# A change to a kernel

A Trainium2 kernel in raw Bass. Each change is traced through the code before it is run; then its result is given, and at the end why.

## The inputs

From the reference program:

~~~python
kernel_name = 'mk_seq_postln_d2_jaxref_r8_61a16f'
~~~

The reference program's inputs, by name, type and shape:

~~~text
L0_attn_hidden_states: float32 [4, 1024, 128]
L0_attn_Wq: float32 [128, 128]
L0_attn_Wk: float32 [128, 128]
L0_attn_Wv: float32 [128, 128]
L0_attn_conv_q: float32 [128, 4]
L0_attn_conv_k: float32 [128, 4]
L0_attn_conv_v: float32 [128, 4]
L0_attn_Wb: float32 [4, 128]
L0_attn_Wmix: float32 [4, 128]
L0_attn_norm_w: float32 [32]
L0_attn_Wo: float32 [128, 128]
L0_ffn_router_w: float32 [8, 128]
L0_ffn_w1: float32 [8, 256, 128]
L0_ffn_w2: float32 [8, 128, 256]
L1_attn_a_param: float32 [128]
L1_attn_w_in: float32 [8, 16, 16]
L1_attn_w_a: float32 [8, 16, 16]
L1_ffn_w1_w: float32 [512, 128]
L1_ffn_w1_s: float32 [512]
L1_ffn_w2_w: float32 [512, 128]
L1_ffn_w2_s: float32 [512]
L1_ffn_h1_w: float32 [512, 512]
L1_ffn_h1_s: float32 [512]
L1_ffn_h2_w: float32 [512, 512]
L1_ffn_h2_s: float32 [512]
L1_ffn_w3_w: float32 [128, 512]
L1_ffn_w3_s: float32 [128]
~~~

## The kernel

This version passes the check below. Parts that the changes do not touch are left out, as marked.

~~~python
from contextlib import ExitStack
import numpy as np
import concourse.bass as bass
import concourse.mybir as mybir
from concourse.alu_op_type import AluOpType as ALU
F32 = mybir.dt.float32
F32R = mybir.dt.float32r
U32 = mybir.dt.uint32
ACT = mybir.ActivationFunctionType
AX = mybir.AxisListType
B, L, D = 4, 1024, 128
NH, DK, C = 4, 32, 32
TOK = 128
NT = L // TOK
W = B * TOK
CN = TOK // C
CT = B * CN
NC = NT * CT
TAPS = 4
HALO = TAPS - 1
E, HID = 8, 256
HC = HID // 128
FF = 512
FC = FF // 128
LN_EPS, RMS_EPS, L2_EPS = 1e-5, 1e-5, 1e-6
WF = 2 * FF + 2 * FC * FF + FC * 128
WM = 2 * E * HID
WCH = WF // NT
SK, SQ, SV, SATT, SKT, SVT = range(6)
NPACK = 6
C_ID, C_MEAN, C_HEAD, C_CAUSAL, C_EYE, C_SEL = 0, 128, 256, 384, 416, 448
N_CONST = C_SEL + E
V_S1, V_S2, V_HS1, V_HS2, V_S3, V_NORM, V_AP = 0, 4, 8, 12, 16, 17, 18
V_EPS, V_L2E, N_VEC = 19, 20, 21
def build(nc, io):
    ctx = ExitStack()
    with ctx:
        top = [(nc.sbuf_base + 63) // 64 * 64]
        def cols(shape):
            n = 4
            for d in shape[1:]:
                n *= d
            return (n + 31) // 32 * 32
        def over(name, shape, dt, at):
            return nc.alloc_sbuf_tensor_at(name, shape, dt, offset=at)
        def sb(name, shape, dt=F32):
            at = top[0]
            top[0] += cols(shape)
            return over(name, shape, dt, at)
        def ps(name):
            return ctx.enter_context(nc.psum_tensor(name, [128, 512], F32))
        def sem(name):
            return ctx.enter_context(nc.semaphore(name))
# ... lines 54 to 75 left out
        a1, a2, a3, a4, a5, oT = (sb(n, [128, W]) for n in ("a1", "a2", "a3", "a4", "a5", "oT"))
        temps = top[0]
        m1, m2, m3, m4 = (sb(n, [128, W]) for n in ("m1", "m2", "m3", "m4"))
# ... lines 79 to 90 left out
        fah = sb("fah", [128, FC, W], F32R); fal = sb("fal", [128, FC, W], F32R)
        at_fb = top[0]
        fbh = sb("fbh", [128, FC, W], F32R); fbl = sb("fbl", [128, FC, W], F32R)
        at_wm = top[0]
        wmh = sb("wmh", [128, WM], F32R); wml = sb("wml", [128, WM], F32R)
        wfh = sb("wfh", [128, WF], F32R); wfl = sb("wfl", [128, WF], F32R)
# ... lines 97 to 110 left out
        bank = [ps(f"bank{i}") for i in range(8)]
        t1, t2, t3, t4, t5 = a1, a2, a3, a4, a5
        O_G, O_U, O_H1, O_H2, O_W3 = 0, FF, 2 * FF, 2 * FF + FC * FF, 2 * FF + 2 * FC * FF
        O_UP, O_DN = 0, E * HID
# ... lines 115 to 126 left out
        S = {n: sem(n) for n in names}
# ... lines 128 to 130 left out
        START = """beta_proj qkv_proj qkv_act sq_done ss_done rs_ln rs_act kq_done qn_done gram_done bt_ready beta_tmp
# ... lines 132 to 135 left out
        def after(name, n):
            return S[name], n + (1 if name in START else 0)
        block = ctx.enter_context(nc.Block())
        V, A, P, G = nc.vector, nc.scalar, nc.tensor, nc.gpsimd
        def rep(ap, axis, n):
            shape = list(ap.shape)
            shape[axis] = n
            return ap.broadcast_to(shape)
        def heads(n):
            return rep(cst[:, C_HEAD:C_HEAD + 128].rearrange("p (o h c) -> p o h c", o=1, h=NH), 1, n)
        def f32(ap):
            return ap.bitcast(F32)
        def by_seq(ap):
            return ap.rearrange("p (b n) -> p b n", b=B)
        LN_EXP = "natural_log_exp_and_others"
        def by_chunk(ap):
            return ap.rearrange("p (c i) -> p c i", c=CT)
        def schedule(eng, dense, tails):
            dense(None, 0, None)
            tails(None, None, 0, None)
            dense(0, 1, None)
            tails(None, 0, 1, None)
            dense(1, 2, None)
            tails(0, 1, 2, None)
            dense(2, 3, 0)
            with eng.Fori(2, NT - 2) as t:
                tails(t - 1, t, t + 1, t - 2)
                dense(t + 1, t + 2, t - 1)
            tails(NT - 3, NT - 2, NT - 1, NT - 4)
            dense(NT - 1, None, NT - 3)
            tails(NT - 2, NT - 1, None, NT - 3)
            dense(None, None, NT - 2)
            tails(NT - 1, None, None, NT - 2)
            dense(None, None, NT - 1)
            tails(None, None, None, NT - 1)
        @block.sync
        def _(sp):
            def load_x(t):
                sp.dma_start(xt[:, :, :], io["xh"][:, bass.ds(t * B, B), :]).then_inc(S["x_in"], 16)
            def load_tile(t):
                sp.wait_ge(*after("y1", t))
                load_x(t)
                sp.wait_ge(*after("o_ready", t))
                sp.dma_start(pk[:, :, 1:, :], io["pack"][:, bass.ds(t * CT, CT), :, :]).then_inc(S["pk_loaded"], 16)
                sp.dma_start(tb[:, :, :, :].rearrange("p b n c -> p (b n) c"),
                             io["tt"][:, bass.ds(t * CT, CT), :]).then_inc(S["tb_in"], 16)
            def store_out(t):
                sp.wait_ge(*after("x4", t + 1))
                sp.dma_start(io["out"][:, bass.ds(t * W, W)], f1[:, :]).then_inc(S["out_stored"], 16)
            sp.dma_start(cst[:, :], io["cst"]).then_inc(S["cst_in"], 16)
            sp.dma_start(wqkv[:, :, :], io["wqkv"]).then_inc(S["conv_in"], 16)
            sp.dma_start(conv[:, :, :, :], io["conv"]).then_inc(S["conv_in"], 16)
            sp.dma_start(vec[:, :], io["vec"]).then_inc(S["w_in"], 16)
            sp.dma_start(wsm[:, :, :], io["wsm"]).then_inc(S["w_in"], 16)
            sp.dma_start(wr[:, :], io["wr"]).then_inc(S["fw_in"], 16)
            sp.dma_start(iota[:, :], io["iota"]).then_inc(S["fw_in"], 16)
            load_x(0)
            with sp.Fori(0, NT) as t:
                sp.wait_ge(*after("ws_lo", t))
                sp.dma_start(ws[:, :], io["wf"][:, bass.ds(t * WCH, WCH)]).then_inc(S["ws_in"], 16)
                sp.wait_ge(*after("beta_proj", t + 1))
                sp.wait_ge(S["xt_ready"], t + 1)
                sp.dma_start(xt[:, :, :], io["xh"][:, bass.ds((t + 1) * B, B), :]).then_inc(S["x_in"], 16)
                sp.wait_ge(*after("gram_read", 2 * t + 2))
                sp.dma_start(io["pack"][:, bass.ds(t * CT, CT), :, :], pk[:, :, 1:, :]).then_inc(S["pk_stored"], 16)
            sp.wait_ge(*after("qkv_proj", 3 * NT))
            sp.dma_start(stg[:, :], io["wm"]).then_inc(S["wm_in"], 16)
            sp.wait_ge(S["tt_read"], 8)
            sp.dma_start(io["tt"], kkc[:, :, :]).then_inc(S["tt_stored"], 16)
            sp.wait_ge(S["tt_stored"], 16)
            sp.wait_ge(*after("pk_stored", 16 * NT))
            def dense(m, a, f):
                pass
            def tails(f, m, a, l):
                if a is not None and (not isinstance(a, int) or a < NT - 1):
                    load_tile(a + 1)
                if l is not None:
                    store_out(l)
            load_tile(0)
            schedule(sp, dense, tails)
            sp.wait_ge(*after("out_stored", 16 * NT))
        @block.tensor
        def _(pe):
            def mm(out, lhsT, rhs, start=True, stop=True, skip=False):
                return P.matmul(out, lhsT, rhs, start=start, stop=stop, skip_group_check=skip)
            def mm3(out, wh, wl, xh, xl, start=True, stop=True):
                mm(out, wh, xl, start=start, stop=False)
                mm(out, wl, xh, start=False, stop=False)
                return mm(out, wh, xh, start=False, stop=stop)
            def flat(ap):
                return ap.rearrange("p h c -> p (h c)")
            def project(t):
                pe.wait_ge(S["x_in"], 16 * t + 16)
                pe.wait_ge(*after("bt_ready", t))
                mm(by_seq(bank[3][:, :]), wsm[:, 0, :], xv).then_inc(S["beta_proj"], 1)
                pe.wait_ge(S["xt_ready"], t + 1)
                for m in range(3):
                    pe.wait_ge(*after("qkv_act", 3 * t + m))
                    for k in range(TAPS):
                        i = mm3(by_seq(bank[m][:, :]), wtaph[:, m, k, :], wtapl[:, m, k, :],
                                xth[:, :, k:k + TOK], xtl[:, :, k:k + TOK], start=k == 0, stop=k == TAPS - 1)
                    i.then_inc(S["qkv_proj"], 1)
            def squares(t):
                for m in range(2):
                    pe.wait_ge(*after("sq_done", 2 * t + m + 1))
                    pe.wait_ge(*after("rs_ln", 2 * t))
                    mm(bank[4 + m][:, :], head_w, [t1, t2][m][:, :]).then_inc(S["ss_done"], 1)
            def gram(t):
                for g in range(2):
                    pe.wait_ge(*after("qn_done", t + 1))
                    pe.wait_ge(*after("kexp_done", 2 * t + g + 1))
                    pe.wait_ge(*after("gram_read", 2 * t))
                    for c in range(8):
                        i = mm(bank[6 + g][:, c * 64:(c + 1) * 64], flat(spread[:, c, :, :]),
                               flat(pk[:, g * 8 + c, SK:SQ + 1, :]))
                    i.then_inc(S["gram_done"], 1)
# ... lines 252 to 280 left out
            pe.wait_ge(*after("ws_lo", NT))
            def mean_product(n, t, src, bk):
                pe.wait_ge(*after("y" + n, t + 1))
                mm(bank[bk][:, :], mean_w, src[:, :]).then_inc(S["mu" + n], 1)
            def var_product(n, t, src, bk):
                pe.wait_ge(S["sq" + n], t + 1)
                mm(bank[bk][:, :], mean_w, src[:, :]).then_inc(S["var" + n], 1)
            def delta_wu(t, n):
                pe.wait_ge(S["texp_ready"], CN * t + n + 1)
                pe.wait_ge(S["pk_loaded"], 16 * t + 16)
                pe.wait_ge(*after("wu_ready", CN * t + n))
                for b in range(B):
                    i = mm(bank[0][:, b * 64:(b + 1) * 64], flat(texp[:, n % 2, b, :, :]),
                           flat(pk[:, b * CN + n, SKT:SVT + 1, :]))
                i.then_inc(S["m2_done"], 1)
            def delta_attn(t, n):
                k = CN * t + n
                pe.wait_ge(*after("wu_ready", k + 1))
                pe.wait_ge(*after("qp_step", 2 * k))
                for b in range(B):
                    i = mm(bank[1][:, b * 64:(b + 1) * 64], flat(spread[:, 2 * b, :, :]),
                           flat(pk[:, b * CN + n, SATT:SKT + 1, :]))
                i.then_inc(S["m4_done"], 1)
                pe.wait_ge(*after("o_copied", k))
                for b in range(B):
                    mm(bank[2][:, b * 64:(b + 1) * 64], flat(spread[:, 2 * b + 1, :, :]),
                       flat(pk[:, b * CN + n, SATT:SKT + 1, :]), start=b == 0, stop=False, skip=True)
            def delta_state(t, n):
                k = CN * t + n
                pe.wait_ge(*after("qp_step", 2 * k + 2))
                pe.wait_ge(*after("s_ready", k))
                for b in range(B):
                    i = mm(bank[2][:, b * 64:(b + 1) * 64], flat(sexp[:, b, :, :]),
                           flat(qpc[:, b, :, :]), start=False, stop=b == B - 1, skip=True)
                i.then_inc(S["os_done"], 1)
            def up(t, e):
                pe.wait_ge(*after("x1", t + 1))
                for c in range(HC):
                    pe.wait_ge(*after("gelu_done", 3 * (E * t + e) - 1 + c if e else 3 * E * t))
                    o = O_UP + e * HID + c * 128
                    mm3(bank[4 + c][:, :], wmh[:, o:o + 128], wml[:, o:o + 128], x1h[:, :], x1l[:, :])\
                        .then_inc(S["up_done"], 1)
            def gate_rows(t, e):
                pe.wait_ge(*after("gt_ready", t + 1))
                pe.wait_ge(*after("gb_ready", E * t + e))
                mm(bank[7][:, :], sel[0:40, e:e + 1].broadcast_to([40, 128]), gtT[0:40, :]).then_inc(S["gbp_done"], 1)
            def down(t, e):
                pe.wait_ge(*after("lo0", E * t + e + 1))
                pe.wait_ge(*after("yg_ready", E * t + e))
                for c in range(HC):
                    if c == 1:
                        pe.wait_ge(*after("lo1", E * t + e + 1))
                    o, s = O_DN + (e * HC + c) * 128, (e % 2) * HC + c
                    i = mm3(bank[6][:, :], wmh[:, o:o + 128], wml[:, o:o + 128], fbh[:, s, :], fbl[:, s, :],
                            start=c == 0, stop=c == HC - 1)
                i.then_inc(S["dn_done"], 1)
            def dense(m, a, f):
# ... lines 338 to 341 left out
                for e in range(E):
# ... lines 343 to 353 left out
                    if a is not None and e == 4:
# ... lines 355 to 357 left out
                        mm(by_seq(bank[3][:, :]), wsm[:, 1, :], xv).then_inc(S["mixl_done"], 1)
                    if m is not None and e:
                        down(m, e - 1)
                    if a is not None and e % 2 and e < E - 1:
                        delta_wu(a, e // 2 + 1)
                    if f is not None and e == E - 1:
                        if a is not None:
                            pe.wait_ge(*after("mix_act", a + 1))
                        var_product("4", f, f2, 3)
                if m is not None:
                    down(m, E - 1)
            def output_product(f):
                for c in range(FC):
                    pe.wait_ge(S["f2_ready"], FC * f + c + 1)
                    w = O_W3 + c * 128
                    i = mm3(bank[6][:, :], wfh[:, w:w + 128], wfl[:, w:w + 128], fah[:, c, :], fal[:, c, :],
                            start=c == 0, stop=c == FC - 1)
                i.then_inc(S["w3_done"], 1)
            def glu(f, c):
                o = 4 + 2 * (c % 2)
                pe.wait_ge(*after("g_act", FC * f + max(c - 1, 0)))
                g, u = O_G + c * 128, O_U + c * 128
                mm3(bank[o][:, :], wfh[:, g:g + 128], wfl[:, g:g + 128], x3h[:, :], x3l[:, :]).then_inc(S["g_done"], 1)
                pe.wait_ge(*after("glu_f", FC * f + max(c - 1, 0)))
                mm3(bank[o + 1][:, :], wfh[:, u:u + 128], wfl[:, u:u + 128], x3h[:, :], x3l[:, :]).then_inc(S["u_done"], 1)
            def hidden(f, o, base, xh, xl, ready, done):
                for c in range(FC):
                    if o == 0:
                        pe.wait_ge(*(after(ready, FC * f + c + 1)))
                    w = base + c * FF + o * 128
                    i = mm3(bank[4 + o][:, :], wfh[:, w:w + 128], wfl[:, w:w + 128], xh[:, c, :], xl[:, c, :],
                            start=c == 0, stop=c == FC - 1)
                i.then_inc(S[done], 1)
            def tails(f, m, a, l):
                if f is not None:
                    last = f + 2 if m is not None else NT
                    pe.wait_ge(*after("x3_ready", f + 1))
                    pe.wait_ge(*after("gelu_done", 3 * E * last))
                    glu(f, 0)
                if m is not None:
                    mean_product("2", m, m1, 0)
                if f is not None:
                    pe.wait_ge(*after("y4", f))
# ... lines 401 to 403 left out
                if a is not None:
                    pe.wait_ge(S["osq_done"], a + 1)
                    pe.wait_ge(*after("o_copied", CN * a + CN))
                    mm(bank[2][:, :], head_w, a2[:, :]).then_inc(S["oss_done"], 1)
                if f is not None:
                    glu(f, 2)
                if m is not None:
                    var_product("2", m, m2, 1)
                if f is not None:
                    glu(f, 3)
                    pe.wait_ge(*after("g_act", FC * f + FC - 1))
                    hidden(f, 0, O_H1, fah, fal, "fa_ready", "h1_done")
                    pe.wait_ge(*after("g_act", FC * f + FC))
                if a is not None:
                    pe.wait_ge(S["og_done"], a + 1)
                    if l is not None:
                        pe.wait_ge(*after("rs4", 2 * l + 1))
                    mm(bank[3][:, :], wsm[:, 2, :], a3[:, :]).then_inc(S["wo_done"], 1)
                if m is not None:
                    pe.wait_ge(S["x2"], m + 1)
                    mm(bank[0][:, :], wsm[:, 3, :], x2[:, :]).then_inc(S["lru_proj"], 1)
                    mm(bank[1][:, :], wsm[:, 4, :], x2[:, :]).then_inc(S["lru_proj"], 1)
                if f is not None:
                    hidden(f, 1, O_H1, fah, fal, "fa_ready", "h1_done")
                if a is not None:
                    pe.wait_ge(S["ors_done"], 2 * a + 2)
                    mean_product("1", a, a1, 2)
                if f is not None:
                    hidden(f, 2, O_H1, fah, fal, "fa_ready", "h1_done")
                if a is not None:
                    var_product("1", a, a2, 3)
                if f is not None:
                    hidden(f, 3, O_H1, fah, fal, "fa_ready", "h1_done")
                if m is not None:
                    pe.wait_ge(S["lru_t"], 2 * m + 2)
                    mean_product("3", m, m1, 0)
                if f is not None:
                    hidden(f, 0, O_H2, fbh, fbl, "fb_ready", "h2_done")
                if a is not None:
                    pe.wait_ge(*after("x1", a + 1))
                    for b in range(B):
                        i = mm(bank[2][:, b * E:(b + 1) * E], x1[:, b * TOK:(b + 1) * TOK], wr[:, :])
                    i.then_inc(S["r_done"], 1)
                if m is not None:
                    var_product("3", m, m2, 1)
                if f is not None:
                    hidden(f, 1, O_H2, fbh, fbl, "fb_ready", "h2_done")
                    hidden(f, 2, O_H2, fbh, fbl, "fb_ready", "h2_done")
                if a is not None:
                    pe.wait_ge(S["gate_ready"], a + 1)
                    for b in range(B):
                        i = mm(bank[3][0:E, b * TOK:(b + 1) * TOK], gate[:, b, :], ident)
                    i.then_inc(S["gtp_done"], 1)
                if f is not None:
                    hidden(f, 3, O_H2, fbh, fbl, "fb_ready", "h2_done")
                    pe.wait_ge(S["h2_act"], FC * f + FC)
                if m is not None:
                    pe.wait_ge(*after("d3", m + 1))
                    pe.wait_ge(*after("rs3", 2 * m + 1))
            schedule(pe, dense, tails)
        @block.scalar
        def _(act):
            eps = vec[:, V_EPS:V_EPS + 1]
            l2e = vec[:, V_L2E:V_L2E + 1]
# ... lines 468 to 472 left out
            with act.Fori(0, NT) as t:
# ... lines 474 to 485 left out
                act.wait_ge(S["ws_in"], 16 * t + 16)
                A.activation(wfh[:, bass.ds(t * WCH, WCH)], ws[:, :], ACT.Copy).then_inc(S["ws_hi"], 1)
                for m in range(2):
                    act.wait_ge(*after("ss_done", 2 * t + m + 1))
# ... lines 490 to 500 left out
            for g in range(2):
                c = slice(g * WM // 2, (g + 1) * WM // 2)
                A.activation(wmh[:, c], stg[:, c], ACT.Copy).then_inc(S["wm_hi"], 1)
            def square(n, t, src, dst):
                act.wait_ge(*after("d" + n, t + 1) if n in "134" else (S["d" + n], t + 1))
                A.activation(dst[:, :], src[:, :], ACT.Square).then_inc(S["sq" + n], 1)
            def rstd_ln(n, t, bk, dst):
                act.wait_ge(S["var" + n], t + 1)
                A.activation(dst[:, :], bank[bk][:, :], ACT.Ln, bias=eps).then_inc(S["rs" + n], 1)
            def rstd_exp(n, t, dst):
                act.wait_ge(*after("rs" + n, 2 * t + 1) if n in "34" else (S["rs" + n], 2 * t + 1))
                A.activation(dst[:, :], dst[:, :], ACT.Exp, scale=-0.5).then_inc(S["rs" + n], 1)
            def dense(m, a, f):
                for e in range(E):
                    if m is not None:
# ... lines 516 to 522 left out
                        act.wait_ge(*after("dn_done", E * m + max(e - 1, 0)))
                        A.activation(fbh[:, s, :], bank[4][:, :], ACT.Gelu).then_inc(S["gelu_done"], 1)
                        act.wait_ge(S["up_done"], HC * k + 2)
                        act.wait_ge(*after("lo1", k))
# ... lines 527 to 538 left out
            def silu(f, c):
                act.wait_ge(S["g_done"], FC * f + c + 1)
                act.wait_ge(*after("glu_f", FC * f + max(c - 1, 0)))
                A.activation(gb[:, c % 2, :], bank[4 + 2 * (c % 2)][:, :], ACT.Silu,
                             scale=vec[:, V_S1 + c:V_S1 + c + 1]).then_inc(S["g_act"], 1)
            def gelu(f, o, done, acted, v, free, n):
                act.wait_ge(S[done], FC * f + o + 1 + (1 if done in START else 0))
                act.wait_ge(*after(free, n))
                A.activation(hf[:, o % 2, :], bank[4 + o][:, :], ACT.Gelu, scale=vec[:, v + o:v + o + 1])\
                    .then_inc(S[acted], 1)
            def gelu1(f, o):
                if o < 2:
                    gelu(f, o, "h1_done", "h1_act", V_HS1, "fa_ready", FC * f + 3 + o)
                else:
                    gelu(f, o, "h1_done", "h1_act", V_HS1, "fb_ready", FC * f + o - 1)
            def gelu2(f, o):
                if o < 2:
                    gelu(f, o, "h2_done", "h2_act", V_HS2, "fb_ready", FC * f + 3 + o)
                else:
                    gelu(f, o, "h2_done", "h2_act", V_HS2, "f2_ready", FC * f + o - 1)
            def tails(f, m, a, l):
                F_, M_, A_, L_ = f is not None, m is not None, a is not None, l is not None
                if F_:
                    act.wait_ge(*after("yg_ready", E * (f + 2 if M_ else NT)))
                    silu(f, 0)
                if A_:
                    act.wait_ge(*after("o_ready", a + 1))
                    A.activation(a2[:, :], a1[:, :], ACT.Square).then_inc(S["osq_done"], 1)
                if F_:
                    silu(f, 1)
                if M_:
                    square("2", m, m1, m2)
                if F_:
                    silu(f, 2)
                    silu(f, 3)
                if A_:
                    act.wait_ge(S["oss_done"], a + 1)
                    A.activation(a5[:, :], bank[2][:, :], ACT.Ln, scale=1.0 / DK, bias=eps).then_inc(S["ors_done"], 1)
                if L_:
                    rstd_ln("4", l, 3, f3)
                if M_:
                    rstd_ln("2", m, 1, m3)
                if A_:
                    act.wait_ge(S["ors_done"], 2 * a + 1)
                    A.activation(a5[:, :], a5[:, :], ACT.Exp, scale=-0.5).then_inc(S["ors_done"], 1)
                if M_:
                    rstd_exp("2", m, m3)
                if L_:
                    rstd_exp("4", l, f3)
                if F_:
                    gelu1(f, 0)
                if M_:
                    act.wait_ge(S["x2"], m + 1)
                    act.wait_ge(S["lru_proj"], 2 * m + 1)
                    A.activation(m1[:, :], bank[0][:, :], ACT.Tanh, scale=0.5).then_inc(S["lru_t"], 1)
                    act.wait_ge(S["lru_proj"], 2 * m + 2)
                    A.activation(m2[:, :], bank[1][:, :], ACT.Tanh, scale=0.5).then_inc(S["lru_t"], 1)
                if F_:
                    gelu1(f, 1)
                if A_ or M_:
                    A.preload_act_table_set(LN_EXP)
                if M_:
                    act.wait_ge(S["lru_t"], 2 * m + 2)
                    A.activation(m4[:, :], m2[:, :], ACT.Exp, scale=spv[:, 11:12], bias=spv[:, 11:12])\
                        .then_inc(S["lru_a"], 1)
                    A.activation(m3[:, :], m2[:, :], ACT.Exp, scale=spv[:, 10:11], bias=spv[:, 10:11])\
                        .then_inc(S["lru_a"], 1)
                    act.wait_ge(S["lru_m"], m + 1)
                    A.activation(m4[:, :], m4[:, :], ACT.Ln, scale=-1.0).then_inc(S["lru_l"], 1)
                    act.wait_ge(S["lru_l"], m + 1)
                    A.activation(m4[:, :], m4[:, :], ACT.Exp, scale=0.5).then_inc(S["lru_mult"], 1)
                if A_:
                    square("1", a, a1, a2)
                    rstd_ln("1", a, 3, a4)
                    rstd_exp("1", a, a4)
                if F_:
                    gelu1(f, 2)
                    gelu1(f, 3)
                if M_:
                    square("3", m, m1, m2)
                if F_:
                    gelu2(f, 0)
                if M_:
                    A.preload_act_table_set(LN_EXP)
                    rstd_ln("3", m, 1, m3)
                    rstd_exp("3", m, m3)
                if F_:
                    gelu2(f, 1)
                if A_:
                    act.wait_ge(S["tk3"], a + 1)
                    A.activation(gw[:, :, 0], gw[:, :, 1], ACT.Tanh, scale=0.5).then_inc(S["th_done"], 1)
                if F_:
                    gelu2(f, 2)
                    gelu2(f, 3)
            schedule(act, dense, tails)
        @block.gpsimd
        def _(pool):
            for name in START:
                pool.sem_inc(S[name], 1)
            pool.wait_ge(S["cst_in"], 16)
            pool.wait_ge(S["conv_in"], 32)
            G.tensor_tensor(wtap[:, :, :, :], rep(wqkv[:, :, :].rearrange("p m (o n) -> p m o n", o=1), 2, TAPS),
                            conv[:, :, :, :], ALU.mult).then_inc(S["wtap_f"], 1)
            pool.wait_ge(S["wtap_hi"], 1)
            G.tensor_tensor(wtapl[:, :, :, :], wtap[:, :, :, :], f32(wtaph[:, :, :, :]), ALU.subtract)\
                .then_inc(S["wtap_done"], 1)
            with pool.Fori(0, NT) as t:
# ... lines 646 to 651 left out
                cs = bass.ds(t * WCH, WCH)
                G.tensor_tensor(wfl[:, cs], ws[:, :], f32(wfh[:, cs]), ALU.subtract).then_inc(S["ws_lo"], 1)
            pool.wait_ge(S["kkt_read"], 8)
            pool.wait_ge(S["tinit"], 2)
# ... lines 656 to 670 left out
            def t_spread(a, n):
                pool.wait_ge(S["tb_in"], 16 * a + 16)
                pool.wait_ge(*after("m2_done", CN * a + max(n - 1, 0)))
                G.tensor_tensor(texp[:, n % 2, :, :, :], rep(tb[:, :, n:n + 1, :], 2, NH), heads(B), ALU.mult)\
                    .then_inc(S["texp_ready"], 1)
            def dense(m, a, f):
                for e in range(E):
                    if m is not None:
                        k = E * m + e
                        pool.wait_ge(S["hi1"], k + 1)
                        s = (e % 2) * HC + 1
                        G.tensor_tensor(fbl[:, s, :], hf[:, 1, :], f32(fbh[:, s, :]), ALU.subtract)\
# ... lines 683 to 693 left out
            def tails(f, m, a, l):
                if f is not None:
                    for c in range(FC):
                        pool.wait_ge(S["glu_hi"], FC * f + c + 1)
                        G.tensor_tensor(fal[:, c, :], hf[:, c % 2, :], f32(fah[:, c, :]), ALU.subtract)\
                            .then_inc(S["fa_ready"], 1)
                    for o in range(FC):
                        pool.wait_ge(S["h1_hi"], FC * f + o + 1)
                        G.tensor_tensor(fbl[:, o, :], hf[:, o % 2, :], f32(fbh[:, o, :]), ALU.subtract)\
                            .then_inc(S["fb_ready"], 1)
                    for o in range(FC):
                        pool.wait_ge(S["h2_hi"], FC * f + o + 1)
                        G.tensor_tensor(fal[:, o, :], hf[:, o % 2, :], f32(fah[:, o, :]), ALU.subtract)\
                            .then_inc(S["f2_ready"], 1)
                if a is not None and (not isinstance(a, int) or a < NT - 1):
                    t_spread(a + 1, 0)
                    t_spread(a + 1, 1)
# ... lines 711 to 714 left out
        def _(dve):
# ... lines 716 to 724 left out
            def sp_op(i):
                i.then_inc(S["sp_step"], 1)
                n_sp[0] += 1
                dve.wait_ge(S["sp_step"], n_sp[0])
# ... lines 729 to 745 left out
            def split_x(t):
                dve.wait_ge(S["x_in"], 16 * t + 16)
                dve.wait_ge(*after("qkv_proj", 3 * t))
                V.tensor_copy(xth[:, :, :], xt[:, :, :]).then_inc(S["xt_hi"], 1)
                dve.wait_ge(S["xt_hi"], t + 1)
                tt(xtl[:, :, :], xt[:, :, :], f32(xth[:, :, :]), ALU.subtract).then_inc(S["xt_ready"], 1)
# ... lines 752 to 809 left out
            dve.wait_ge(S["tt_stored"], 16)
            def centre(n, t, buf, bk):
                dve.wait_ge(S["mu" + n], t + 1)
                tt(buf[:, :], buf[:, :], bank[bk][:, :], ALU.subtract).then_inc(S["d" + n], 1)
            def scale(n, t, buf, rs, out):
                dve.wait_ge(*after("rs" + n, 2 * t + 2) if n in "34" else (S["rs" + n], 2 * t + 2))
                return tt(out[:, :], buf[:, :], rs[:, :], ALU.mult)
            def delta_spread(t, n):
                k = CN * t + n
                dve.wait_ge(*after("m2_done", k + 1))
                dve.wait_ge(*after("os_done", k))
                tt(spread[:, :, :, :], rep(bank[0][:, 0:256].rearrange("p (s o c) -> p s o c", s=8, o=1), 2, NH),
                   heads(8), ALU.mult).then_inc(S["wu_ready"], 1)
            def delta_qp(t, n):
                k = CN * t + n
                dve.wait_ge(S["m4_done"], k + 1)
                bk = bank[1][:, 0:256].rearrange("p (b s c) -> p b s c", b=B, s=2)
                tt(qpc[:, :, 0, :], pk[:, n:CT:CN, SQ, :], bk[:, :, 0, :], ALU.subtract).then_inc(S["qp_step"], 1)
                tt(qpc[:, :, 1, :], rep(eye.rearrange("p (o c) -> p o c", o=1), 1, B), bk[:, :, 1, :],
                   ALU.subtract).then_inc(S["qp_step"], 1)
            def delta_out(t, n):
                k = CN * t + n
                dve.wait_ge(*after("os_done", k + 1))
                ob = bank[2][:, 0:256].rearrange("p (b s c) -> p b s c", b=B, s=2)
                for h in range(NH):
                    i = V.transpose(sexp[32 * h:32 * h + 32, :, h, :], ob[32 * h:32 * h + 32, :, 1, :])
                i.then_inc(S["s_ready"], 1)
                V.tensor_copy(oT[:, :].rearrange("p (b n c) -> p b n c", b=B, n=CN)[:, :, n, :], ob[:, :, 0, :])\
                    .then_inc(S["o_copied"], 1)
            def gated(m, e):
                k = E * m + e
                dve.wait_ge(*after("dn_done", k + 1))
                dve.wait_ge(*after("gb_ready", k + 1))
                dve.wait_ge(*after("acc_ready", (E - 1) * m + max(e - 1, 0)))
                tt(yg[:, e % 2, :], bank[6][:, :], gb[:, e % 2, :], ALU.mult).then_inc(S["yg_ready"], 1)
            def dense(m, a, f):
                if a is not None:
                    delta_spread(a, 0)
                for e in range(E):
                    if m is not None:
# ... lines 850 to 852 left out
                        dve.wait_ge(*after("dn_done", E * m + max(e - 1, 0)))
                        tt(fbl[:, s, :], hf[:, 0, :], f32(fbh[:, s, :]), ALU.subtract).then_inc(S["lo0"], 1)
                        dve.wait_ge(*after("gelu_done", 3 * k + 3))
                        V.tensor_copy(fbh[:, s + 1, :], hf[:, 1, :]).then_inc(S["hi1"], 1)
                    if a is not None:
                        (delta_out if e % 2 else delta_qp)(a, e // 2)
# ... lines 859 to 863 left out
                    if e == 0:
                        x = m - 1 if m is not None else f + 1 if f is not None else NT
                        if not isinstance(x, int) or 0 <= x < NT:
                            if f is not None:
                                dve.wait_ge(*after("y4", f + 1))
                            scale("3", x, m1, m3, x3).then_inc(S["x3_hi"], 1)
                            dve.wait_ge(S["x3_hi"], 2 * x + 1)
                            V.tensor_copy(x3h[:, :], x3[:, :]).then_inc(S["x3_hi"], 1)
# ... lines 872 to 879 left out
                if a is not None:
# ... lines 881 to 886 left out
                    dve.wait_ge(S["mix_o"], 2 * a + 2)
                    stt(by_chunk(a1[:, :]), by_chunk(a3[:, :]), 0.5, vT, ALU.mult, ALU.add).then_inc(S["o_ready"], 1)
                if m is not None:
                    gated(m, E - 1)
                    dve.wait_ge(*after("acc_ready", (E - 1) * (m + 1)))
                    dve.wait_ge(*after("yg_ready", E * (m + 1)))
                    tt(m1[:, :], acc[:, :], yg[:, (E - 1) % 2, :], ALU.add).then_inc(S["y2"], 1)
            def tails(f, m, a, l):
                F_, M_, A_, L_ = f is not None, m is not None, a is not None, l is not None
                def glu(c):
                    k = FC * f + c
                    dve.wait_ge(*after("g_act", k + 1))
                    dve.wait_ge(S["u_done"], k + 1)
                    if c == 0:
                        dve.wait_ge(*after("lo1", E * (f + 2 if M_ else NT)))
                    dve.wait_ge(*after("fa_ready", FC * f + max(c - 1, 0)))
                    stt(hf[:, c % 2, :], bank[5 + 2 * (c % 2)][:, :], vec[:, V_S2 + c:V_S2 + c + 1],
                        gb[:, c % 2, :], ALU.mult, ALU.mult).then_inc(S["glu_f"], 1)
                    dve.wait_ge(*after("glu_f", k + 1))
                    V.tensor_copy(fah[:, c, :], hf[:, c % 2, :]).then_inc(S["glu_hi"], 1)
                def hi(o, acted, done, dst, used, n):
                    dve.wait_ge(S[acted], FC * f + o + 1)
                    dve.wait_ge(*after(used, n))
                    V.tensor_copy(dst[:, o, :], hf[:, o % 2, :]).then_inc(S[done], 1)
                def hi1(o):
                    if F_:
                        hi(o, "h1_act", "h1_hi", fbh, "h2_done", FC * f)
                def hi2(o):
                    if F_:
                        hi(o, "h2_act", "h2_hi", fah, "h1_done", FC * f + FC)
                if F_:
                    glu(0)
                if M_:
                    centre("2", m, m1, 0)
                if F_:
                    glu(1)
                    glu(2)
                    glu(3)
                if A_:
                    dve.wait_ge(S["ors_done"], 2 * a + 2)
                    stt(a3[:, :], a1[:, :], vec[:, V_NORM:V_NORM + 1], a5[:, :], ALU.mult, ALU.mult)\
                        .then_inc(S["og_done"], 1)
                if M_:
                    scale("2", m, m1, m3, x2).then_inc(S["x2"], 1)
                if L_:
                    scale("4", l, f1, f3, f1).then_inc(S["x4"], 1)
                hi1(0)
                if A_:
                    dve.wait_ge(S["wo_done"], a + 1)
                    tt(by_seq(a1[:, :]), by_seq(bank[3][:, :]), xv, ALU.add).then_inc(S["y1"], 1)
                if M_:
                    dve.wait_ge(S["lru_t"], 2 * m + 1)
                    stt(m1[:, :], m1[:, :], 1.0, x2[:, :], ALU.add, ALU.mult).then_inc(S["lru_gx"], 1)
                    dve.wait_ge(S["lru_a"], 2 * m + 1)
                    ts(m4[:, :], m4[:, :], 1.0, -1e-19, ALU.subtract, ALU.min).then_inc(S["lru_m"], 1)
                    dve.wait_ge(S["lru_mult"], m + 1)
                    dve.wait_ge(S["lru_gx"], m + 1)
                    stt(m1[:, :], m1[:, :], 0.5, m4[:, :], ALU.mult, ALU.mult).then_inc(S["lru_b"], 1)
                    dve.wait_ge(S["lru_b"], m + 1)
                    dve.wait_ge(*after("hst_ready", m))
                    for b in range(B):
                        c = slice(b * TOK, (b + 1) * TOK)
                        i = V.tensor_tensor_scan(m2[:, c], m3[:, c], m1[:, c], hst[:, b:b + 1], ALU.mult, ALU.add)
                    i.then_inc(S["lru_scan"], 1)
                    dve.wait_ge(S["lru_scan"], m + 1)
                    V.tensor_copy(hst[:, :], m2[:, TOK - 1:W:TOK]).then_inc(S["hst_ready"], 1)
                    tt(m1[:, :], m2[:, :], x2[:, :], ALU.add).then_inc(S["y3"], 1)
                hi1(1)
                if A_:
                    centre("1", a, a1, 2)
                hi1(2)
                if A_:
                    dve.wait_ge(*after("gelu_done", 3 * E * a))
                    scale("1", a, a1, a4, x1).then_inc(S["x1_hi"], 1)
                    dve.wait_ge(S["x1_hi"], 2 * a + 1)
                    V.tensor_copy(x1h[:, :], x1[:, :]).then_inc(S["x1_hi"], 1)
                    dve.wait_ge(S["x1_hi"], 2 * a + 2)
                    tt(x1l[:, :], x1[:, :], f32(x1h[:, :]), ALU.subtract).then_inc(S["x1"], 1)
                hi1(3)
                if M_:
                    centre("3", m, m1, 0)
                hi2(0)
                if A_:
                    dve.wait_ge(S["r_done"], a + 1)
                    V.tensor_copy(lg[:, :, :], bank[2][:, 0:B * E].rearrange("p (b e) -> p b e", b=B))\
                        .then_inc(S["lg_ready"], 1)
                    dve.wait_ge(*after("lg_ready", a + 1))
                    V.memset(mf[:, :, :], 0.0)
                    for b in range(B):
                        i = V.max(mx[:, b, :], lg[:, b, :])
                    i.then_inc(S["tk1"], 1)
# ... lines 978 to 980 left out
                        i = V.max_index(mi[:, b, :], mx[:, b, :], lg[:, b, :])
                    i.then_inc(S["tk2"], 1)
                    dve.wait_ge(S["tk2"], a + 1)
                    V.tensor_copy(mf[:, :, :], mi[:, :, 0:2]).then_inc(S["tk4"], 1)
                    dve.wait_ge(S["tk4"], a + 1)
                    for s in range(2):
                        i = tt(gt2[:, :, s, :], rep(iota[:, :].rearrange("p (o e) -> p o e", o=1), 1, B),
                               rep(mf[:, :, s:s + 1], 2, E), ALU.is_equal)
                    i.then_inc(S["tk5"], 1)
                hi2(1)
                if A_:
                    dve.wait_ge(S["th_done"], a + 1)
                    ts(gw[:, :, 1], gw[:, :, 0], -0.5, 0.5, ALU.mult, ALU.add).then_inc(S["tk6"], 1)
                    dve.wait_ge(S["tk6"], 2 * a + 1)
                    ts(gw[:, :, 0], gw[:, :, 0], 0.5, 0.5, ALU.mult, ALU.add).then_inc(S["tk6"], 1)
                    dve.wait_ge(S["tk6"], 2 * a + 2)
                    dve.wait_ge(S["tk5"], a + 1)
                    for s in range(2):
                        i = tt(gt2[:, :, s, :], gt2[:, :, s, :], rep(gw[:, :, s:s + 1], 2, E), ALU.mult)
                    i.then_inc(S["tk7"], 1)
                    dve.wait_ge(S["tk7"], a + 1)
                    tt(gate[:, :, :], gt2[:, :, 0, :], gt2[:, :, 1, :], ALU.add).then_inc(S["gate_ready"], 1)
                hi2(2)
                hi2(3)
                if A_:
                    dve.wait_ge(S["gtp_done"], a + 1)
                    V.tensor_copy(gtT[0:E, :], bank[3][0:E, :]).then_inc(S["gt_hi"], 1)
# ... lines 1008 to 1010 left out
def _layout(a):
    f = lambda n: np.asarray(a[n], dtype=np.float32)
    T = lambda m: np.ascontiguousarray(m.T)
    x = f("L0_attn_hidden_states")
    xp = np.pad(x, ((0, 0), (HALO, 0), (0, 0)))
    xh = np.stack([xp[b, t * TOK:t * TOK + TOK + HALO].T for t in list(range(NT)) + [NT - 1] for b in range(B)], axis=1)
    order = ("k", "q", "v")
    wqkv = np.stack([f(f"L0_attn_W{m}").T for m in order], axis=1)
    conv = np.stack([np.broadcast_to(f(f"L0_attn_conv_{m}").T[None], (128, TAPS, 128)) for m in order], axis=1)
    rep = lambda m: np.repeat(m, DK, axis=0).T
    def blocks(w):
        out = np.zeros((128, 128), np.float32)
        s = w.shape[1]
        for h in range(w.shape[0]):
            out[h * s:(h + 1) * s, h * s:(h + 1) * s] = w[h]
        return out
# ... lines 1027 to 1044 left out
    vec[:, V_NORM] = np.tile(f("L0_attn_norm_w"), NH)
# ... lines 1046 to 1056 left out
def program(nc, ins):
    io = {n: nc.dram_tensor(f"in_{n}", v.shape, F32, kind="ExternalInput").ap() for n, v in ins.items()}
    io["out"] = nc.dram_tensor("out_0", (128, NT * W), F32, kind="ExternalOutput").ap()
    io["pack"] = nc.dram_tensor("pack", (128, NC, NPACK - 1, C), F32, kind="Internal").ap()
    io["tt"] = nc.dram_tensor("tt", (128, NC, C), F32, kind="Internal").ap()
    build(nc, io)
def kernel(**inputs):
    import concourse.bacc as bacc
    from concourse.bass_utils import run_bass_kernel_spmd
    ins = _layout(inputs)
    nc = bacc.Bacc("TRN2", target_bir_lowering=False, num_devices=1)
    program(nc, ins)
    r = run_bass_kernel_spmd(nc, [{f"in_{n}": v for n, v in ins.items()}], core_ids=[0])
    out = r.results[0]["out_0"]
    return out.reshape(128, NT, B, TOK).transpose(2, 1, 3, 0).reshape(B, L, D)
~~~

## The check

Each version is built for the chip and then run in the instruction-level simulator with its race detector on. The run must end, and the outputs must be finite and agree with the reference within bounds. A version can fail by a data race, a semaphore race, a deadlock, NaN or inf, wrong values, a read of memory that it has not written, or a refusal by the build. The simulator fills memory that was never written with NaN and refuses most reads of bytes that still belong to an earlier tile. The race detector takes semaphore waits and drains, with what follows from them, as order. Queue order serves between TensorE's matmuls and transposes, except in the row-tile case below; on another engine it does not order a compute instruction's write after an earlier compute instruction's read, whatever the distance. It also counts as data races, when nothing orders them, two engines on one PSUM bank and 32-partition quadrant, reads included; two matmuls from different row tiles of one tiling mode into one bank and quadrant; and two Pool instructions in which different Q7 cores both read or both write the same 16 partitions, the cores being counted from each operand's start partition. A wait on an engine's compute instruction covers its earlier compute instructions. Most reads of SBUF or PSUM bytes last written under another tensor's name are refused, padding included.

## Change 1, to the kernel above

~~~diff
--- before.py
+++ after.py
@@ -381,13 +381,14 @@
                 pe.wait_ge(*after("glu_f", FC * f + max(c - 1, 0)))
                 mm3(bank[o + 1][:, :], wfh[:, u:u + 128], wfl[:, u:u + 128], x3h[:, :], x3l[:, :]).then_inc(S["u_done"], 1)
             def hidden(f, o, base, xh, xl, ready, done):
-                for c in range(FC):
-                    if o == 0:
-                        pe.wait_ge(*(after(ready, FC * f + c + 1)))
-                    w = base + c * FF + o * 128
-                    i = mm3(bank[4 + o][:, :], wfh[:, w:w + 128], wfl[:, w:w + 128], xh[:, c, :], xl[:, c, :],
+                for c, p in [(c, p) for c in range(FC - 1) for p in (o, o + 1)] + [(FC - 1, o), (FC - 1, o + 1)]:
+                    if o == 0 and p == 0:
+                        pe.wait_ge(*after(ready, FC * f + c + 1))
+                    w = base + c * FF + p * 128
+                    i = mm3(bank[4 + p][:, :], wfh[:, w:w + 128], wfl[:, w:w + 128], xh[:, c, :], xl[:, c, :],
                             start=c == 0, stop=c == FC - 1)
-                i.then_inc(S[done], 1)
+                    if c == FC - 1:
+                        i.then_inc(S[done], 1)
             def tails(f, m, a, l):
                 if f is not None:
                     last = f + 2 if m is not None else NT
@@ -412,8 +413,9 @@
                 if f is not None:
                     glu(f, 3)
                     pe.wait_ge(*after("g_act", FC * f + FC - 1))
+                    pe.wait_ge(*after("glu_f", FC * f + FC - 1))
                     hidden(f, 0, O_H1, fah, fal, "fa_ready", "h1_done")
-                    pe.wait_ge(*after("g_act", FC * f + FC))
+                    pe.wait_ge(*after("glu_f", FC * f + FC))
                 if a is not None:
                     pe.wait_ge(S["og_done"], a + 1)
                     if l is not None:
@@ -423,8 +425,6 @@
                     pe.wait_ge(S["x2"], m + 1)
                     mm(bank[0][:, :], wsm[:, 3, :], x2[:, :]).then_inc(S["lru_proj"], 1)
                     mm(bank[1][:, :], wsm[:, 4, :], x2[:, :]).then_inc(S["lru_proj"], 1)
-                if f is not None:
-                    hidden(f, 1, O_H1, fah, fal, "fa_ready", "h1_done")
                 if a is not None:
                     pe.wait_ge(S["ors_done"], 2 * a + 2)
                     mean_product("1", a, a1, 2)
@@ -433,11 +433,6 @@
                 if a is not None:
                     var_product("1", a, a2, 3)
                 if f is not None:
-                    hidden(f, 3, O_H1, fah, fal, "fa_ready", "h1_done")
-                if m is not None:
-                    pe.wait_ge(S["lru_t"], 2 * m + 2)
-                    mean_product("3", m, m1, 0)
-                if f is not None:
                     hidden(f, 0, O_H2, fbh, fbl, "fb_ready", "h2_done")
                 if a is not None:
                     pe.wait_ge(*after("x1", a + 1))
@@ -445,17 +440,18 @@
                         i = mm(bank[2][:, b * E:(b + 1) * E], x1[:, b * TOK:(b + 1) * TOK], wr[:, :])
                     i.then_inc(S["r_done"], 1)
                 if m is not None:
-                    var_product("3", m, m2, 1)
+                    pe.wait_ge(S["lru_t"], 2 * m + 2)
+                    mean_product("3", m, m1, 0)
                 if f is not None:
-                    hidden(f, 1, O_H2, fbh, fbl, "fb_ready", "h2_done")
                     hidden(f, 2, O_H2, fbh, fbl, "fb_ready", "h2_done")
                 if a is not None:
                     pe.wait_ge(S["gate_ready"], a + 1)
                     for b in range(B):
                         i = mm(bank[3][0:E, b * TOK:(b + 1) * TOK], gate[:, b, :], ident)
                     i.then_inc(S["gtp_done"], 1)
+                if m is not None:
+                    var_product("3", m, m2, 1)
                 if f is not None:
-                    hidden(f, 3, O_H2, fbh, fbl, "fb_ready", "h2_done")
                     pe.wait_ge(S["h2_act"], FC * f + FC)
                 if m is not None:
                     pe.wait_ge(*after("d3", m + 1))
@@ -587,14 +583,15 @@
                     rstd_exp("4", l, f3)
                 if F_:
                     gelu1(f, 0)
+                    gelu1(f, 1)
                 if M_:
                     act.wait_ge(S["x2"], m + 1)
                     act.wait_ge(S["lru_proj"], 2 * m + 1)
                     A.activation(m1[:, :], bank[0][:, :], ACT.Tanh, scale=0.5).then_inc(S["lru_t"], 1)
                     act.wait_ge(S["lru_proj"], 2 * m + 2)
                     A.activation(m2[:, :], bank[1][:, :], ACT.Tanh, scale=0.5).then_inc(S["lru_t"], 1)
-                if F_:
-                    gelu1(f, 1)
+                if A_:
+                    square("1", a, a1, a2)
                 if A_ or M_:
                     A.preload_act_table_set(LN_EXP)
                 if M_:
@@ -608,7 +605,6 @@
                     act.wait_ge(S["lru_l"], m + 1)
                     A.activation(m4[:, :], m4[:, :], ACT.Exp, scale=0.5).then_inc(S["lru_mult"], 1)
                 if A_:
-                    square("1", a, a1, a2)
                     rstd_ln("1", a, 3, a4)
                     rstd_exp("1", a, a4)
                 if F_:
@@ -618,11 +614,6 @@
                     square("3", m, m1, m2)
                 if F_:
                     gelu2(f, 0)
-                if M_:
-                    A.preload_act_table_set(LN_EXP)
-                    rstd_ln("3", m, 1, m3)
-                    rstd_exp("3", m, m3)
-                if F_:
                     gelu2(f, 1)
                 if A_:
                     act.wait_ge(S["tk3"], a + 1)
@@ -630,6 +621,10 @@
                 if F_:
                     gelu2(f, 2)
                     gelu2(f, 3)
+                if M_:
+                    A.preload_act_table_set(LN_EXP)
+                    rstd_ln("3", m, 1, m3)
+                    rstd_exp("3", m, m3)
             schedule(act, dense, tails)
         @block.gpsimd
         def _(pool):
@@ -931,9 +926,11 @@
                 if L_:
                     scale("4", l, f1, f3, f1).then_inc(S["x4"], 1)
                 hi1(0)
+                hi1(1)
                 if A_:
                     dve.wait_ge(S["wo_done"], a + 1)
                     tt(by_seq(a1[:, :]), by_seq(bank[3][:, :]), xv, ALU.add).then_inc(S["y1"], 1)
+                    centre("1", a, a1, 2)
                 if M_:
                     dve.wait_ge(S["lru_t"], 2 * m + 1)
                     stt(m1[:, :], m1[:, :], 1.0, x2[:, :], ALU.add, ALU.mult).then_inc(S["lru_gx"], 1)
@@ -951,10 +948,6 @@
                     dve.wait_ge(S["lru_scan"], m + 1)
                     V.tensor_copy(hst[:, :], m2[:, TOK - 1:W:TOK]).then_inc(S["hst_ready"], 1)
                     tt(m1[:, :], m2[:, :], x2[:, :], ALU.add).then_inc(S["y3"], 1)
-                hi1(1)
-                if A_:
-                    centre("1", a, a1, 2)
-                hi1(2)
                 if A_:
                     dve.wait_ge(*after("gelu_done", 3 * E * a))
                     scale("1", a, a1, a4, x1).then_inc(S["x1_hi"], 1)
@@ -962,10 +955,10 @@
                     V.tensor_copy(x1h[:, :], x1[:, :]).then_inc(S["x1_hi"], 1)
                     dve.wait_ge(S["x1_hi"], 2 * a + 2)
                     tt(x1l[:, :], x1[:, :], f32(x1h[:, :]), ALU.subtract).then_inc(S["x1"], 1)
+                hi1(2)
                 hi1(3)
                 if M_:
                     centre("3", m, m1, 0)
-                hi2(0)
                 if A_:
                     dve.wait_ge(S["r_done"], a + 1)
                     V.tensor_copy(lg[:, :, :], bank[2][:, 0:B * E].rearrange("p (b e) -> p b e", b=B))\
@@ -987,6 +980,7 @@
                         i = tt(gt2[:, :, s, :], rep(iota[:, :].rearrange("p (o e) -> p o e", o=1), 1, B),
                                rep(mf[:, :, s:s + 1], 2, E), ALU.is_equal)
                     i.then_inc(S["tk5"], 1)
+                hi2(0)
                 hi2(1)
                 if A_:
                     dve.wait_ge(S["th_done"], a + 1)
~~~

### Trace

1. The diff, hunk by hunk.
- PE `hidden`: each call now makes two outputs, `p = o` and `o + 1`, in banks 4+p. The waits on `ready` are kept only for `p == 0`, and `done` is incremented once per output.
- PE `tails`, after `glu(f, 3)`: a wait on `glu_f` FC*f+3 is added, and the later wait becomes `glu_f` FC*f+4.
- PE: the H1 and H2 calls for outputs 1 and 3 go. `mean_product("3")` (bank 0) moves behind the router matmuls and `var_product("3")` (bank 1) behind `gtp_done`.
- ACT: `gelu1(f, 1)` moves before the Tanhs, `square("1")` (a2) before the table preload, and the rs3 pair (m3) to the end.
- DVE: `hi1(1)` moves before y1, `centre("1")` right after y1, `hi1(2)` after the x1 split, and `hi2(0)` after tk5.

2. Counts and indices of `hidden`. With FC = 4 and o = 0 the list is (0,0),(0,1),(1,0),(1,1),(2,0),(2,1),(3,0),(3,1). With o = 2 it is the same with p = 2, 3. Each bank gets `start` at c = 0 and `stop` at c = 3, and the two groups use different banks, so neither clears the other's written bits. `done` rises by 2 per call, by 4 per tile, in order 0, 1, 2, 3. `gelu` waits for FC*f+o+1, plus one for a START name, which still matches. The weight columns `base + c*FF + p*128` match the former ones.

3. H1 into banks 4 and 5: are the GLU readers finished? `glu` c = 2 put g in bank 4 and u in bank 5. DVE's `glu(2)` waits for `g_act` k+1 before its increment, so `glu_f` FC*f+3 covers the Silu read of bank 4 and the DVE read of bank 5. For banks 6 and 7 (c = 3), `glu_f` FC*f+4 covers both likewise, and it stands before `hidden(f, 2, O_H1, ...)`. Closed.

4. H2 outputs 0 and 1 write banks 4 and 5 again. Their last readers are `gelu1(f, 0)` and `gelu1(f, 1)`. The first matmul, (0,0), waits for `fb_ready` 4f+1. That comes from Pool's subtract for o = 0, behind `h1_hi` 4f+1, behind `h1_act` 4f+1, which is `gelu1(f, 0)`. Bank 4 is safe. The second matmul, (0,1), has no wait because p is 1, and it writes bank 5 with `start=True`. What orders it after `gelu1(f, 1)`, whose increment is `h1_act` 4f+2? Only the wait `fb_ready` 4f+2 would, and that stands before (1,0), one matmul later. Some other earlier PE wait must do it.

5. Middle trip, f = t-1, m = t, a = t+1. Before H2, PE runs `mean_product("1", a, a1, 2)`, which waits for `y1`. On DVE, y1 now follows `hi1(1)`, which waits for `h1_act` 4f+2. So the read of bank 5 is covered. The same holds for `tails(0, 1, 2, None)` and `tails(NT - 3, NT - 2, NT - 1, NT - 4)`, where a is present.

6. Last trips. `tails(NT - 2, NT - 1, None, NT - 3)` has f = 6, m = 7, a = None. The PE waits after H1 outputs 0 and 1 are `glu_f` 28 (with offset), `x2` 8, then H1 outputs 2 and 3 (no wait, since o = 2), then H2 with `fb_ready` 25. `x2` is incremented on DVE before `hi1(0)`, so it covers no gelu. `mean_product("1")` and `var_product("1")` are skipped. `mean_product("3")`, whose wait on `lru_t` would come after `gelu1(f, 1)` on ACT, now stands after H2's first half. So (0,1) writes bank 5 knowing only `gelu1(6, 0)` to be complete.
Does Pool or DVE carry more? Of `h1_act`, `hi1(0)` waits only for 25, and Pool's o = 0 step waits only for `h1_hi` 25. Neither has seen `h1_act` 26. ACT queue order puts `gelu1(1)` after `gelu1(0)`, so the earlier one's completion says nothing of the later one. The ACT read and the PE write meet on bank 5 in all four quadrants, unordered. `tails(NT - 1, None, None, NT - 2)` (f = 7) has the same gap, with even fewer waits. In the old code output 1 of H2 came after all four `fb_ready` waits.
The Trainium skill's PSUM page requires a semaphore guard per bank and quadrant between such engines and says the hardware does not arbitrate. Likely timing may keep the two apart, but no semaphore does.

7. H2 outputs 2 and 3, banks 6 and 7: the preceding call waited for `fb_ready` 4f+4, behind all four `h1_act`. Closed.

8. Does a deadlock come first? With all three stages present, DVE `hi1(1)` needs H1 output 1, which PE issues in the first call. `centre("1")` needs mu1, which PE issues after `lru_proj`, whose `x2` is earlier on DVE. ACT `square("1")` needs d1, and nothing before d1 needs ACT beyond `gelu1(1)`. rs1 needs var1, issued after H1 only. `hi1(2)` and `hi1(3)` follow x1, and `gelu1(2)` follows rs1 on ACT. H2 then gets its four `fb_ready`. `centre("3")` needs mu3, issued after H2's first half and `r_done`, both supplied earlier on DVE. `hi2(0)` needs `gelu2(0)`, behind sq3, behind d3: supplied. th_done needs tk3, and ACT has only `gelu2(0)` and `gelu2(1)` before it, which need `fb_ready` only. rs3 needs var3, after `gate_ready`; PE's final wait on `h2_act` needs `gelu2(3)`, which is before rs3 on ACT. No cycle.

9. Moved buffers. a2's rewrite by `square("1")` follows ACT's own wait on `oss_done`, the PE reader of a2. Bank 3's y1 read precedes var1 through `y1`. Bank 2's router write follows `x1`, behind d1's read. Banks 0 and 1 are reused after `lru_t` 2m+2. m2 is rewritten by `square("3")` after `d3`, which follows the y3 read on DVE through mu3. These close.

10. The fault found is an unordered ACT read and PE write of PSUM bank 5 in the two tails with f present and a absent. It does not depend on the schedule for a detector that follows semaphores. Nothing stops the run earlier on the printed lines. The forecast is a data race, first at f = 6.

Verdict before the run: it fails with a data race (chance of passing: 6 in 100).

### Result

The version failed with a data race.

~~~text
PsumBankConflict: PSUM bank conflict (core 0): PE WRITE(bank5) and the earlier Activation READ(bank5) both use PSUM bank 5, partitions 0-31, and nothing orders them: the earlier instruction is Activation instruction #603 and engine PE is only synchronized with Activation instructions through #602.
Prior Instruction I-3983 : ACT Activation wait:S[fa_ready]>=29 out=[dt.float32@hf_76_set+512:[[1024, 128], [1, 512]]] in=[dt.float32@bank5_set:[[512, 128], [1, 512]], 0, dt.float32@vec_50_set+9:[[21, 128], [1, 1]], 0] func=ActivationFunctionType.Gelu  update:S[h1_act]++1
Current Instruction I-2750 :  PE Matmult out=[dt.float32@bank5_set:[[512, 128], [1, 512]]] in=[dt.float32r@fbl_103_set:[[2048, 128], [1, 512]], dt.float32r@wfh_106_set+3200:[[5632, 128], [1, 128]]] start_tensor_calc=True stop_tensor_calc=False tile_size=(128, 128) tile_position=(0, 0) 
~~~

## Trying a fix

Step 6 found it: Activation #603 is gelu1(6, 1) (fa_ready>=29), reading bank5; the PE Matmult is H2's (0,1), since wfh+3200 is O_H2+128. Synchronization reaches only #602. A wait before that matmul must cover h1_act 26; fb_ready FC*f+2 does, for f = 7 too.

~~~diff
--- before.py
+++ after.py
@@ -383,6 +383,6 @@
             def hidden(f, o, base, xh, xl, ready, done):
                 for c, p in [(c, p) for c in range(FC - 1) for p in (o, o + 1)] + [(FC - 1, o), (FC - 1, o + 1)]:
-                    if o == 0 and p == 0:
-                        pe.wait_ge(*after(ready, FC * f + c + 1))
+                    if o == 0 and (p == 0 or c == 0):
+                        pe.wait_ge(*after(ready, FC * f + c + p + 1))
                     w = base + c * FF + p * 128
                     i = mm3(bank[4 + p][:, :], wfh[:, w:w + 128], wfl[:, w:w + 128], xh[:, c, :], xl[:, c, :],
~~~

Before (0,1) PE now waits for fb_ready FC*f+2, which follows h1_hi and h1_act for output 1, so the Gelu read of bank5 is complete. The thresholds become 1, 2, 2, 3, 4. In H1 the same wait needs only GLU chunk 1; in H2 it needs output 1 of the finished H1 call, so no cycle arises. The remaining risk is a second fault in the moved mean, variance or rs3 steps, some resting on left-out lines. Chance of passing: 87 in 100.

The patched version passed the check.

The run confirms that the added wait closes the pair for f = 6 and f = 7; the patched version was not run on a chip. It cures the fault with more order than needed. `fb_ready` also covers DVE's copy and Pool's subtract, beyond the Gelu read. In H1, where `glu_f` already guards bank 5, (0,1) gives up its overlap with the wait for the second `fa_ready`. No printed place needs the same mend.

## Why change 1 failed

The rule comes from the check and from the PSUM page of the Trainium skill: two engines on one bank and quadrant need a semaphore between them, since the hardware does not arbitrate. Before the change, H2 output 0 took all four `fb_ready` waits before output 1 touched bank 5. The hazard is real on a chip; whether the two would overlap there is not run.

The trace in hindsight. Steps 4 to 6 decided it, down to the first failing f.

Step 8 is false where it says that `gelu2(0)` and `gelu2(1)` "need `fb_ready` only": `gelu` also waits on `h2_done`, through `act.wait_ge(S[done], ...)`. The first H2 call supplies it before PE's `gate_ready` wait, so the no-cycle finding survives.

The failing run got through the loop and the f = 5 tail before f = 6, and did not reach the f = 7 gap of step 6. The patched version ran through both tails, and no second fault showed. Lines 401 to 403 of the PE `tails` are left out. `glu(f, 1)` is printed nowhere in it and must stand there, so the try's statement that the wait in H1 needs only GLU chunk 1 rests on a left-out line.

To carry over. When a loop over outputs is interleaved so that a second PSUM bank is written before the later operand waits, find for that bank a wait that covers its own last reader, and test it in the tails where optional stages, and their incidental waits, are absent.
